# A change to a kernel

A Trainium2 kernel in raw Bass. Each change is traced through the code before it is run; then its result is given, and at the end why.

## The inputs

From the reference program:

~~~python
kernel_name = 'mk_flamingo_gated_d1_seqx_r4_173a1c'
~~~

The reference program's inputs, by name, type and shape:

~~~text
x: float32 [2, 1024, 256]
ctx_1024: float32 [2, 154, 256]
mask_BxS2_bf1: bool [2, 154]
g_xattn: float32 [1]
g_ffn: float32 [1]
L0_xattn_Wq: float32 [256, 256]
L0_xattn_bq: float32 [256]
L0_xattn_Wk: float32 [256, 256]
L0_xattn_bk: float32 [256]
L0_xattn_Wv: float32 [256, 256]
L0_xattn_bv: float32 [256]
L0_xattn_Wo: float32 [256, 256]
L0_xattn_bo: float32 [256]
L0_ffn_Wg: float32 [256, 8]
L0_ffn_W1: float32 [8, 256, 1024]
L0_ffn_b1: float32 [8, 1024]
L0_ffn_W2: float32 [8, 1024, 256]
L0_ffn_b2: float32 [8, 256]
~~~

## The kernel

This version passes the check below. Parts that the changes do not touch are left out, as marked.

~~~python
from contextlib import ExitStack
import concourse.bass as bass
import numpy as np
from concourse import mybir
P = 128
F32, F16, I32, U8 = mybir.dt.float32, mybir.dt.float16, mybir.dt.int32, mybir.dt.uint8
ALU = mybir.AluOpType
ACT = mybir.ActivationFunctionType
AX_X = mybir.AxisListType.X
N_HEADS = 16
TOP_K = 2
EPS = 1e-5
RSQRT_MAGIC = 0x5F3759DF
MASKED = -10000.0
TILES_PER_UNIT = 2
def build(nc, x, ctx, mask, g_xattn, g_ffn, wq, bq, wk, bk, wv, bv, wo, bo, wg, w1, b1, w2, b2, out):
    B, L, D = x.shape
    S = ctx.shape[1]
    E = wg.shape[1]
    F = w1.shape[2]
    N = B * L
    T = N // P
    HD = D // N_HEADS
    VC = 32
    B2_ROWS = 33
    KC = D // P
    NPAIR = N_HEADS // 2
    UT = TILES_PER_UNIT * P
    U = N // UT
    UNITS_PER_BATCH = L // UT
    S2 = S - P
    SP = P + 32
    FC = F // P
    NT = (N * TOP_K + E * (P - 1)) // P
    TAB = (NT + 7) // 8 * 8
    W_CHUNK = 1024
    W_SCALE = 64.0
    PLACES = 8
    LEAD = 3
    EXPERTS_PER_LOAD = 8
    assert D == 256 and HD == 16 and 0 < S2 <= 32 and E == 8
    ROW_ONE = 96
    ROW_MAX = 97
    ROWS = ROW_MAX + N_HEADS
    SCORE_SCALE = 1.0 / float(np.sqrt(HD))
    MASK_ADDEND = MASKED / SCORE_SCALE
    x_t = x.rearrange("b l d -> (b l) d").rearrange("(t p) d -> p t d", p=P)
    out_t = out[0:N, :].rearrange("(t p) d -> p t d", p=P)
    xn2_dram = nc.dram_tensor("xn2_scratch", [N, D + E], F32).ap()
    xn2_t = xn2_dram.rearrange("(t p) d -> p t d", p=P)
    es = ExitStack()
    with es:
        def sb(name, shape, dt=F32):
            return es.enter_context(nc.sbuf_tensor(name, shape, dt))
        def sem(name):
            return es.enter_context(nc.semaphore(name))
# ... lines 57 to 64 left out
        Z = sb("Z", [P, T, E])
# ... lines 66 to 81 left out
            stats1 = sb("stats1", [P, T, 6])
            var1, newton1, half_bits1 = sb("var1", [P, T]), sb("newton1", [P, T]), sb("half_bits1", [P, T], I32)
# ... lines 84 to 92 left out
        with ExitStack() as es_tail:
            outer, es = es, es_tail
            WT_qo = sb("WT_qo", [P, 2, KC, D])
            outT = sb("outT", [P, 2, 2 * UT])
            attn, attnT = sb("attn", [P, 2, D]), sb("attnT", [P, 2, KC, P])
            xn2 = attn
            xn2T = attnT
            stats, mv = sb("stats", [P, 2, 6]), sb("mv", [P, 2, 2])
            var, rstd, newton = sb("var", [P, 2]), sb("rstd", [P, 2]), sb("newton", [P, 2])
            half_bits = sb("half_bits", [P, 2], I32)
            recip = sb("recip", [P, 2, N_HEADS])
            with ExitStack() as es_attn:
                es = es_attn
                kst = sb("kst", [P, B, NPAIR, 2, SP], F16)
                kst_late.append(sb("kst_late1", [P, NPAIR, 2 * (SP - P)], F16))
                v_a.append(sb("v_a1", [P, N_HEADS, VC]))
# ... lines 109 to 111 left out
                mv1, rstd1 = sb("mv1", [P, T, 2]), sb("rstd1", [P, T])
# ... lines 113 to 121 left out
                before, ones = sb("before", [P, P], F16), sb("ones", [P, P], F16)
# ... lines 123 to 143 left out
        bank = [es.enter_context(nc.psum_tensor(f"bank{i}", [P, 512], F32)) for i in range(8)]
        XT_BANKS, Y_BANKS, H_BANKS = bank[4:6], bank[6:8], bank[0:4]
        K_BANKS, V_BANKS = bank[6:8], (bank[3], bank[2])
        S2_BANKS, PV_BANKS, A_BANK, Q_BANK, S1_BANKS = bank[0:2], bank[2:4], bank[4], bank[5], bank[6:8]
        x_loaded = [sem(f"x_loaded{u}") for u in range(U)]
# ... lines 149 to 153 left out
        w_turned, wT_made, b1_turned, b1_made = sem("w_turned"), sem("wT_made"), sem("b1_turned"), sem("b1_made")
        kv_filled, kv_made, mask_made = sem("kv_filled"), sem("kv_made"), sem("mask_made")
        kst_sp_landed, kst_pool_landed = sem("kst_sp_landed"), sem("kst_pool_landed")
        v_made, ctx_late_made, kst_late_made = sem("v_made"), sem("ctx_late_made"), sem("kst_late_made")
        bo_gated = sem("bo_gated")
        dve_step = sem("dve_step")
        ln1_done, x_biased = sem("ln1_done"), sem("x_biased")
        pv_evac = sem("pv_evac")
        a_filled, a_evac, q_filled, q_high, q_free = sem("a_filled"), sem("a_evac"), sem("q_filled"), sem("q_high"), sem("q_free")
        qst_landed = [sem(f"qst_landed{i}") for i in range(3)]
        max_landed = [sem(f"max_landed{i}") for i in range(3)]
        s1_filled, rowmax_done, negmax_done = sem("s1_filled"), sem("rowmax_done"), sem("negmax_done")
        s2_filled, exp_done, pv_done = sem("s2_filled"), sem("exp_done"), sem("pv_done")
        x2_done, ln2_done = sem("x2_done"), sem("ln2_done")
# ... lines 168 to 180 left out
        h_used, y_made, scattered = sem("h_used"), sem("y_made"), sem("scattered")
        def x_unit(u):
            return X_early[:, 2 * u:2 * u + 2, :] if u < 2 else X_late[:, 2 * u - 4:2 * u - 2, :]
        ITEMS = NPAIR + 2
        FRAMES = range(U + 2)
        def live(u):
            return 0 <= u < U
        A_USES = [("xT", 0), ("xT", 1), ("maxT", 0), ("xT", 2)]
        A_USES += [(k, u + d) for u in FRAMES for k, d in (("xn2T", -2), ("outT", -1), ("attnT", -1), ("maxT", 1), ("xT", 3)) if live(u + d)]
        Q_USES = [("q", 0), ("q", 1), ("q", 2)]
# ... lines 191 to 193 left out
        EARLY, LATE = slice(0, T - TILES_PER_UNIT), slice(T - TILES_PER_UNIT, T)
        TAB_BANK = bank[6]
        QST_PER_USE, MAX_PER_USE = 12 * 16, 2 * 16
        KST_SP, KST_POOL = 16 * 8, 16 * 16
        def item_heads(i):
            return ("pair", i - 1 - i // 5) if i % 5 else ("late", i // 5)
# ... lines 200 to 204 left out
        SETUP_CHUNKS = 4
        W_SLOTS = {u: ((0, 3, 7), (0, 3, 6, 8))[u % 2] if u < U else () for u in FRAMES}
        w_steps = [(u, i) for u in FRAMES for i in W_SLOTS[u]]
        assert len(w_steps) == len(chunks) - SETUP_CHUNKS
        bias_at = {SETUP_CHUNKS - 1: 0, **{SETUP_CHUNKS + w_steps.index((u - 1, W_SLOTS[u - 1][0])): u for u in range(1, U)}}
        def max_items(u, i):
            return [(u + 1, NPAIR + 2 * i + k) for k in range(2)] if i < 4 else [(u + 2, 2 * (i - 6) + k) for k in range(2)] if i >= 6 else []
        def stack_keys(engine, grp, src, rs, landed):
            for r in rs:
                row = 32 * grp + 16 * (r % 2)
                engine.dma_start(kst[row:row + 16, :, r // 2:NPAIR:4, r % 2, 0:S],
                                 src[16 * r:16 * r + 16, :, :, :].rearrange("p b c s -> p (b c) s")).then_inc(landed, 16)
        def send_query_high(engine, v, groups=(0, 2)):
            for grp in groups:
                for r in range(4):
                    engine.dma_start(qst[v % 3][32 * grp:32 * grp + 32, r:NPAIR:4, :],
                                     qh[32 * r:32 * r + 32, :, :]).then_inc(qst_landed[v % 3], 16)
        def send_query_low(engine, v):
            for r in range(4):
                engine.dma_start(qst[v % 3][32:64, r:NPAIR:4, :],
                                 ql[32 * r:32 * r + 32, :, :]).then_inc(qst_landed[v % 3], 16)
        block = es.enter_context(nc.Block())
        @block.sync
        def _(sp):
            sp.dma_start(ctx_a[:, :, :], ctx[:, 0:P, :].rearrange("b s d -> s b d")).then_inc(ctx_loaded, 16)
            sp.dma_start(ctx_b[:, :, :], ctx[:, P:S, :].rearrange("b s d -> s b d")).then_inc(ctx_loaded, 16)
            sp.dma_start(x_unit(0), x_t[:, 0:2, :]).then_inc(x_loaded[0], 16)
            for n, w, loaded in ((0, wq, wq_loaded), (2, wv, wv_loaded), (3, wo, wo_loaded)):
                sp.dma_start(W_nat[:, n, :, :], w.rearrange("(c p) d -> p c d", p=P)).then_inc(loaded, 16)
            for u in range(1, 4):
                sp.dma_start(x_unit(u), x_t[:, 2 * u:2 * u + 2, :]).then_inc(x_loaded[u], 16)
            sp.wait_ge(kst_zeroed, 2)
            sp.wait_ge(kv_made, 2 * KC - 1)
# ... lines 238 to 245 left out
            for u in range(4, U):
                sp.dma_start(x_unit(u), x_t[:, 2 * u:2 * u + 2, :]).then_inc(x_loaded[u], 16)
            def send_maxima(v):
                sp.wait_ge(a_evac, a_nth["maxT", v])
                for j in range(2):
                    sp.dma_start(qst[v % 3][ROW_MAX:ROWS, :, j * P:(j + 1) * P],
                                 negmaxT[16 * j:16 * j + 16, :].unsqueeze(1).broadcast_to([16, NPAIR, P])
                                 ).then_inc(max_landed[v % 3], 16)
            def send_query(v):
                sp.wait_ge(q_high, v + 1)
                if v >= 3:
                    sp.wait_ge(s2_filled, ITEMS * (v - 2))
                send_query_high(sp, v)
                sp.wait_ge(q_free, q_nth["q", v])
                send_query_low(sp, v)
# ... lines 261 to 263 left out
            for u in FRAMES:
                if live(u + 1):
                    send_maxima(u + 1)
                if live(u - 1):
                    v = u - 1
                    sp.wait_ge(ln2_done, v + 1)
                    sp.dma_start(xn2_t[:, 2 * v:2 * v + 2, 0:D], xn2[:, :, :]).then_inc(xn2_stored, 16)
                    sp.dma_start(out_t[:, 2 * v:2 * v + 2, :], x_unit(v)).then_inc(x2_stored, 16)
                    if v == 0:
                        sp.dma_start(out[N:N + P, :], X_early[:, 0, :]).then_inc(x2_stored, 16)
                if live(u + 3):
                    send_query(u + 3)
            for n, tiles in enumerate((EARLY, LATE)):
                sp.wait_ge(gates_made, n + 1)
                sp.dma_start(xn2_t[:, tiles, D:D + E], gate_rows[:, tiles, :]).then_inc(gates_stored, 16)
            sp.wait_ge(x2_stored, 16 * (U + 1))
        @block.gpsimd
        def _(pool):
            nc.gpsimd.memset(ident[:, :], 0.0).then_inc(ident_zeroed, 1)
            nc.gpsimd.memset(pad_mask[:, :], 1.0).then_inc(ident_zeroed, 1)
            pool.wait_ge(ident_zeroed, 2)
            nc.gpsimd.affine_select(out=ident[:, :], in_=ident[:, :], compare_op=ALU.not_equal, fill=1.0, base=0,
# ... lines 286 to 292 left out
            for b in range(B):
                nc.gpsimd.memset(kst[:, b, :, :, :], 0.0).then_inc(kst_zeroed, 1)
            pool.wait_ge(kst_zeroed, B)
            for b in range(B):
# ... lines 297 to 299 left out
            def load(n):
                src = chunks[n][0]
                dst = W_stage[n % 2][:, :]
                if len(src.shape) == 3:
                    dst = dst.rearrange("p (c d) -> p c d", c=4)
                pool.dma_start(dst, src).then_inc(w_staged[n % 2], 16)
            pool.wait_ge(x_loaded[0], 16)
            load(0)
            pool.wait_ge(kst_zeroed, 2)
            pool.wait_ge(kv_made, 2 * KC - 1)
            stack_keys(pool, 1, kh, range(8), kst_pool_landed)
            pool.wait_ge(kv_made, 2 * KC)
            stack_keys(pool, 2, kl, range(8), kst_pool_landed)
            load(1)
            pool.wait_ge(select_made, B)
            nc.gpsimd.memset(b2_stage[:, :], 0.0).then_inc(b2_zeroed, 1)
            pool.wait_ge(b2_zeroed, 1)
            for n, (_, high, low) in enumerate(chunks):
                if n in bias_at:
                    u = bias_at[n]
                    pool.wait_ge(bo_gated, 1)
                    pool.wait_ge(ln1_done, u + 1)
                    nc.gpsimd.tensor_tensor(x_unit(u), x_unit(u),
                                            bias_o[:, :].unsqueeze(1).broadcast_to([P, 2, D]), ALU.add).then_inc(x_biased, 1)
                if n < SETUP_CHUNKS:
                    pool.wait_ge(w_high, n + 1)
                    nc.gpsimd.tensor_tensor(low, W_stage[n % 2][:, :], high, ALU.subtract).then_inc(w_setup_ready, 1)
                if n + 2 < len(chunks):
                    if n < SETUP_CHUNKS:
                        pool.wait_ge(w_setup_ready, n + 1)
                    else:
                        pool.wait_ge(w_ready, n + 1 - SETUP_CHUNKS)
                    load(n + 2)
            pool.wait_ge(pv_done, ITEMS * U)
            nc.gpsimd.memset(ones[:, :], 1.0).then_inc(consts2_made, 1)
            nc.gpsimd.memset(before[:, :], 1.0).then_inc(consts2_made, 1)
            pool.wait_ge(consts2_made, 2)
            nc.gpsimd.affine_select(out=before[:, :], in_=before[:, :], compare_op=ALU.is_gt, fill=0.0, base=0,
                                    pattern=[[1, P]], channel_multiplier=-1).then_inc(consts2_made, 1)
            exact = dict(allow_small_or_imprecise_dtypes=True)
            nc.gpsimd.iota(iota_slot[:, :], pattern=[[1, P]], base=0, channel_multiplier=0, **exact).then_inc(consts2_made, 1)
            nc.gpsimd.iota(iota_tile[:, :], pattern=[[1, TAB]], base=0, channel_multiplier=0, **exact).then_inc(consts2_made, 1)
            nc.gpsimd.iota(token_no[:, :], pattern=[[0, TOP_K], [P, T]], base=1, channel_multiplier=1, **exact).then_inc(consts2_made, 1)
            nc.gpsimd.iota(spare_row[:, :], pattern=[[0, 1]], base=N + 1, channel_multiplier=1, **exact).then_inc(consts2_made, 1)
            def gather(t):
                if t >= 3:
                    pool.wait_ge(xt_filled, t - 2)
                    pool.wait_ge(gate_weighed, t - 2)
                nc.gpsimd.indirect_dma_start(out=xg[t % 3][:, :], out_offset=None, in_=xn2_dram,
                                             in_offset=bass.IndirectOffsetOnAxis(ap=gather_tab[:, t:t + 1], axis=0)
                                             ).then_inc(gathered[t % 3], 16)
            def scatter(t):
                pool.wait_ge(y_made, t + 1)
                if t >= 1:
                    pool.wait_ge(scattered, 16 * t)
                nc.gpsimd.indirect_dma_start(out=out, out_offset=bass.IndirectOffsetOnAxis(ap=scatter_tab[:, t:t + 1], axis=0),
                                             in_=y_sb[t % 3][:, :], in_offset=None, compute_op=ALU.add).then_inc(scattered, 16)
            pool.wait_ge(xn2_stored, 16 * U)
            pool.wait_ge(gates_stored, 32)
# ... lines 359 to 370 left out
        BIAS_DMAS = 6
        @block.scalar
        def _(act):
# ... lines 374 to 378 left out
            def weights_high(n):
                if n == E * KC:
                    act.wait_ge(x2_stored, 16 * 3)
                    act.wait_ge(b2_made, 1)
                act.wait_ge(w_staged[n % 2], 16 * (n // 2 + 1))
                ins = nc.scalar.activation(chunks[n][1], W_stage[n % 2][:, :], ACT.Copy, scale=W_SCALE)
                if n < SETUP_CHUNKS:
                    ins = nc.scalar.activation(W_stage[n % 2][:, :], W_stage[n % 2][:, :], ACT.Copy, scale=W_SCALE)
                ins.then_inc(w_high, 1)
            def evacuate_values(v, n):
                act.wait_ge(pv_done, ITEMS * v + 5 * (n + 1))
                if v >= 1:
                    act.wait_ge(q_filled, q_nth["outT", v - 1])
                nc.scalar.activation(outT[:, n, :], PV_BANKS[n][:, :], ACT.Copy).then_inc(pv_evac, 1)
            def evacuate_x(v):
                act.wait_ge(a_filled, a_nth["xT", v])
                if v >= 1:
                    act.wait_ge(q_filled, q_nth["q", v - 1])
                nc.scalar.activation(xnT[:, :, :].rearrange("p c t -> p (c t)"), A_BANK[:, :], ACT.Copy).then_inc(a_evac, 1)
            def query_high(v):
                act.wait_ge(q_filled, q_nth["q", v])
                if v >= 1:
                    act.wait_ge(qst_landed[(v - 1) % 3], QST_PER_USE * ((v - 1) // 3 + 1))
                for c in range(KC):
                    ins = nc.scalar.activation(qh[:, c, :], Q_BANK[:, c * UT:(c + 1) * UT], ACT.Identity, bias=bias_q[:, c:c + 1])
                ins.then_inc(q_high, 1)
            def evacuate_maxima(v):
                act.wait_ge(a_filled, a_nth["maxT", v])
                if v >= 1:
                    act.wait_ge(max_landed[(v - 1) % 3], MAX_PER_USE * ((v - 1) // 3 + 1))
                nc.scalar.activation(negmaxT[:, :], A_BANK[0:2 * N_HEADS, 0:P], ACT.Copy).then_inc(a_evac, 1)
# ... lines 410 to 413 left out
            for n, dst in enumerate((WT_kv[:, 0, :, :], WT_qo[:, 0, :, :])):
                act.wait_ge(w_turned, n + 1)
                nc.scalar.activation(dst.rearrange("p c d -> p (c d)"), bank[2 + n][:, :], ACT.Copy).then_inc(wT_made, 1)
            act.dma_start(gates[:, 0:1], g_xattn.partition_broadcast(P)).then_inc(bias_loaded, 16)
            act.dma_start(gates[:, 1:2], g_ffn.partition_broadcast(P)).then_inc(bias_loaded, 16)
# ... lines 419 to 427 left out
            for n, dst in enumerate((WT_kv[:, 1, :, :], WT_qo[:, 1, :, :])):
                act.wait_ge(w_turned, n + 3)
                nc.scalar.activation(dst.rearrange("p c d -> p (c d)"), bank[n][:, :], ACT.Copy).then_inc(wT_made, 1)
            act.wait_ge(bias_loaded, 16 * BIAS_DMAS)
            nc.scalar.activation(tanh_g[:, :], gates[:, :], ACT.Tanh).then_inc(tanh_made, 1)
# ... lines 433 to 446 left out
            for u in FRAMES:
                for i in range(ITEMS):
# ... lines 449 to 475 left out
                        ins.then_inc(early_marked, 1)
                    if i == 1 and live(u - 2):
                        v = u - 2
                        act.wait_ge(q_filled, q_nth["logits", v])
                        nc.scalar.activation(Z[:, 2 * v:2 * v + 2, :].rearrange("p j e -> p (j e)"), Q_BANK[:, 0:2 * E],
                                             ACT.Exp, scale=-1.0).then_inc(q_free, 1)
                    if i == 4 and live(u - 1):
                        v = u - 1
                        act.wait_ge(a_filled, a_nth["attnT", v])
                        if v >= 1:
                            act.wait_ge(q_filled, q_nth["logits", v - 1])
                        nc.scalar.activation(attnT[:, :, :, :].rearrange("p j c t -> p (j c t)"), A_BANK[:, :], ACT.Copy).then_inc(a_evac, 1)
                    if i == 5 and live(u + 1):
# ... lines 489 to 497 left out
            def to_high(t):
                act.wait_ge(xt_filled, t + 1)
                if t >= 3:
                    act.wait_ge(h_filled, 2 * (t - 2))
                nc.scalar.activation(xh[t % 3][:, :], XT_BANKS[t % 2][:, 0:KC * P], ACT.Copy).then_inc(xh_made, 1)
            act_expert = [act.alloc_register(f"act_expert{t}") for t in range(TAB)]
            def load_experts(t):
                act.reg_load(act_expert[t:t + EXPERTS_PER_LOAD], expert_col[0:1, t:t + EXPERTS_PER_LOAD])
# ... lines 506 to 529 left out
        def _(dve):
            steps = [0]
            def step(ins):
                steps[0] += 1
                ins.then_inc(dve_step, 1)
                dve.wait_ge(dve_step, steps[0])
            two_ones = float(np.array([1.0, 1.0], np.float16).view(np.float32)[0])
            for i in range(3):
                nc.vector.memset(qst[i][ROW_ONE:ROW_ONE + 1, :, :].bitcast(F32), two_ones)
            nc.vector.memset(ctxT[:, :, :, S:SP], 0.0)
            def row_moments(src, stats, mv, var, rstd, half_bits):
                for j in range(2 * len(src)):
                    ins = nc.vector.bn_stats(stats[:, j, :], src[j // 2][:, j % 2, :])
                step(ins)
                for j in range(2 * len(src)):
                    ins = nc.vector.bn_aggr(mv[:, j, :], stats[:, j, :])
                step(ins)
                step(nc.vector.tensor_scalar(var[:, :], mv[:, :, 1], EPS, None, ALU.add))
                step(nc.vector.tensor_scalar(half_bits[:, :], var[:, :].bitcast(I32), 1, None, ALU.logical_shift_right))
                nc.vector.tensor_scalar(var[:, :], var[:, :], -0.5, None, ALU.mult)
                step(nc.vector.tensor_scalar(rstd[:, :].bitcast(I32), half_bits[:, :], -1, RSQRT_MAGIC, ALU.mult, ALU.add))
            def refine_rstd(times, var, rstd, newton):
                for _ in range(times):
                    step(nc.vector.tensor_tensor(newton[:, :], rstd[:, :], rstd[:, :], ALU.mult))
                    step(nc.vector.tensor_tensor(newton[:, :], newton[:, :], var[:, :], ALU.mult))
                    step(nc.vector.scalar_tensor_tensor(out=rstd[:, :], in0=newton[:, :], scalar=1.5, in1=rstd[:, :], op0=ALU.add, op1=ALU.mult))
            def normalise(dst, src, mv, rstd):
                for j in range(2):
                    ins = nc.vector.tensor_scalar(dst[:, j, :], src[:, j, :], mv[:, j, 0:1], rstd[:, j:j + 1], ALU.subtract, ALU.mult)
                return ins
            def layernorm1(v):
                if v >= 1:
                    dve.wait_ge(q_filled, q_nth["q", v - 1])
                normalise(xn, x_unit(v), mv1[:, 2 * v:2 * v + 2, :], rstd1[:, 2 * v:2 * v + 2]).then_inc(ln1_done, 1)
            def weigh_values(j, src):
                values = src[:, :].rearrange("p (h c) -> p h c", c=VC)
                step(nc.vector.reciprocal(recip[:, j, :].unsqueeze(2), values[:, :, HD:HD + 1]))
                return nc.vector.tensor_tensor(attn[:, j, :].rearrange("p (h d) -> p h d", h=N_HEADS), values[:, :, 0:HD],
                                               recip[:, j, :].unsqueeze(2).broadcast_to([P, N_HEADS, HD]), ALU.mult)
            def first_norm(units):
                for u in units:
                    dve.wait_ge(x_loaded[u], 16)
                tiles = slice(2 * units[0], 2 * units[-1] + 2)
                row_moments([x_unit(u) for u in units], stats1[:, tiles, :], mv1[:, tiles, :], var1[:, tiles], rstd1[:, tiles], half_bits1[:, tiles])
                refine_rstd(3, var1[:, tiles], rstd1[:, tiles], newton1[:, tiles])
            def query_low(v):
                dve.wait_ge(q_high, v + 1)
                if v >= 1:
                    dve.wait_ge(qst_landed[(v - 1) % 3], QST_PER_USE * ((v - 1) // 3 + 1))
                for c in range(KC):
                    ins = nc.vector.scalar_tensor_tensor(out=ql[:, c, :], in0=Q_BANK[:, c * UT:(c + 1) * UT], scalar=bias_q[:, c:c + 1],
                                                         in1=qh[:, c, :], op0=ALU.add, op1=ALU.subtract)
                ins.then_inc(q_free, 1)
            def reduce_maxima(v, n):
                g = 2 * NPAIR * v + n
                dve.wait_ge(s1_filled, g + 1)
                nc.vector.reduce_max(rowmax[:, 2 * n:2 * n + 2],
                                     S1_BANKS[g % 2][:, 0:2 * S].rearrange("p (a s) -> p a s", a=2),
                                     AX_X).then_inc(rowmax_done, 1)
            def negate_maxima(v):
                dve.wait_ge(rowmax_done, 2 * NPAIR * (v + 1))
                if v >= 1:
                    dve.wait_ge(a_filled, a_nth["maxT", v - 1])
                nc.vector.tensor_scalar(negmax[:, :], rowmax[:, :], -1.0, None, ALU.mult).then_inc(negmax_done, 1)
            def rank_experts(tiles):
                n = tiles.stop - tiles.start
                step(nc.vector.tensor_scalar(Z[:, tiles, :], Z[:, tiles, :], 1.0, None, ALU.add))
# ... lines 597 to 604 left out
                nc.vector.tensor_scalar(chosen16[:, E * tiles.start:E * tiles.stop], rank[:, tiles, :].rearrange("p t e -> p (t e)"),
                                        float(TOP_K), None, ALU.is_lt).then_inc(chosen_made, 1)
                nc.vector.tensor_scalar(gate_rows[:, tiles, :], sig[:, tiles, :], tanh_g[:, 1:2], 1.0 / W_SCALE, ALU.mult, ALU.mult).then_inc(gates_made, 1)
                for j in range(TOP_K):
                    ins = nc.vector.tensor_scalar(chosen[:, j, tiles, :], rank[:, tiles, :], float(j), None, ALU.is_equal)
                step(ins)
            def find_places(tiles):
                n = tiles.stop - tiles.start
                at = bank[0][:, E * tiles.start:E * tiles.stop].rearrange("p (t e) -> p t e", e=E)
# ... lines 614 to 626 left out
                else:
                    step(ins)
            def mark_tokens(j, tiles):
                for t in range(tiles.start, tiles.stop):
                    n = j * T + t
                    ins = nc.vector.tensor_scalar(at_place[:, n, :], iota_slot[:, :], place_f[:, j, t:t + 1], token_no[:, n:n + 1],
                                                  ALU.is_equal, ALU.mult)
                return ins
            def weights_low(n):
                if n == E * KC:
                    dve.wait_ge(kst_late_made, 1)
                if n == len(chunks) - 4:
                    dve.wait_ge(pv_done, ITEMS * UNITS_PER_BATCH)
                dve.wait_ge(w_high, n + 1)
                _, high, low = chunks[n]
                nc.vector.scalar_tensor_tensor(out=low, in0=W_stage[n % 2][:, :], scalar=W_SCALE, in1=high,
                                               op0=ALU.mult, op1=ALU.subtract).then_inc(w_ready, 1)
# ... lines 644 to 658 left out
            row = slice(ROW_ONE, ROW_ONE + 1)
            nc.vector.tensor_scalar(mask_h[row, :], mask_f[row, :], -MASK_ADDEND, MASK_ADDEND, ALU.mult, ALU.add).then_inc(mask_row_made, 1)
            dve.wait_ge(ctxT0_made, 1)
            dve.wait_ge(ctxT1_made, 1)
# ... lines 663 to 685 left out
            dve.wait_ge(tanh_made, 1)
            nc.vector.tensor_scalar(bias_o[:, :], bias_o[:, :], tanh_g[:, 0:1], None, ALU.mult).then_inc(bo_gated, 1)
            step(nc.vector.tensor_scalar(bias_v_pad[:, :], bias_v[:, :], pad_mask[:, 0:1], None, ALU.mult))
            dve.wait_ge(kv_filled, 3)
# ... lines 690 to 713 left out
            query_low(2)
            for u in FRAMES:
                for i in range(ITEMS):
                    for v, n in max_items(u, i):
                        if live(v):
                            reduce_maxima(v, n)
                    if u == 0 and i == 5:
                        first_norm(list(range(4, U)))
                    if u == 1 and i == 0:
                        last = slice(B2_ROWS - 1, B2_ROWS)
                        b2_low = b2x[last, :, :].bitcast(F16).rearrange("p e d -> p (e d)")
                        step(nc.vector.memset(b2_rows[:, :], 0.0))
                        nc.vector.memset(b2_rows[0:1, :], 1.0)
                        nc.vector.memset(b2_rows[last, :], 1.0)
# ... lines 728 to 736 left out
                        dve.wait_ge(a_filled, a_nth["outT", v])
                        weigh_values(0, A_BANK).then_inc(a_evac, 1)
                        dve.wait_ge(q_filled, q_nth["outT", v])
                        weigh_values(1, Q_BANK).then_inc(q_free, 1)
                    if i == 4 and live(u + 3):
                        layernorm1(u + 3)
                    if i == 5 and live(u - 1):
                        v = u - 1
                        dve.wait_ge(q_filled, q_nth["wo", v])
                        dve.wait_ge(x_biased, v + 1)
                        unit = x_unit(v).rearrange("p j d -> p (j d)")
                        nc.vector.scalar_tensor_tensor(out=unit, in0=Q_BANK[:, :], scalar=tanh_g[:, 0:1], in1=unit,
                                                       op0=ALU.mult, op1=ALU.add).then_inc(q_free, 1)
                        dve.wait_ge(q_free, q_nth["wo", v])
                        row_moments([x_unit(v)], stats, mv, var, rstd, half_bits)
                    if i == 6 and live(u - 1):
                        refine_rstd(2, var, rstd, newton)
                    if i == 7 and live(u - 1):
                        v = u - 1
                        refine_rstd(1, var, rstd, newton)
                        dve.wait_ge(a_filled, a_nth["attnT", v])
                        normalise(xn2, x_unit(v), mv, rstd).then_inc(ln2_done, 1)
                    if i == 8 and live(u + 3):
                        query_low(u + 3)
                    if i >= 1 and i - 1 in W_SLOTS[u]:
                        weights_low(SETUP_CHUNKS + w_steps.index((u, i - 1)))
# ... lines 763 to 798 left out
            dve.wait_ge(tab_filled, 1)
            nc.vector.tensor_scalar(gather_tab[:, :], TAB_BANK[:, 0:TAB], -1.0, 0.0, ALU.add, ALU.max).then_inc(gather_made, 1)
            step(nc.vector.reduce_sum(expert_f[:, :], past[0:1, :, :], AX_X))
            nc.vector.tensor_scalar(expert_col[:, :], expert_f[:, :], float(E - 1), None, ALU.min).then_inc(experts_made, 1)
            nc.vector.tensor_tensor(expert_hot[:, :, :], begun[:, :, :], past[:, :, :], ALU.subtract)
            nc.vector.tensor_scalar(empty[:, :], TAB_BANK[:, 0:TAB], 0.0, None, ALU.is_equal)
            step(nc.vector.tensor_scalar(token_m1[:, :], TAB_BANK[:, 0:TAB], -1.0, None, ALU.add))
            nc.vector.scalar_tensor_tensor(out=scatter_tab[:, :], in0=empty[:, :], scalar=spare_row[:, 0:1], in1=token_m1[:, :],
                                           op0=ALU.mult, op1=ALU.add).then_inc(scatter_made, 1)
            def to_low(t):
                dve.wait_ge(xh_made, t + 1)
                if t >= 3:
                    dve.wait_ge(gate_picked, t - 2)
                nc.vector.tensor_tensor(xl[t % 3][:, :], XT_BANKS[t % 2][:, 0:KC * P], xh[t % 3][:, :], ALU.subtract).then_inc(xl_made, 1)
                nc.vector.tensor_tensor(gate_sel[t % 3][:, :], xg[t % 3][:, D:D + E], expert_hot[:, t, :], ALU.mult).then_inc(gate_weighed, 1)
                dve.wait_ge(gate_weighed, t + 1)
                nc.vector.reduce_sum(gate_tab[:, t:t + 1], gate_sel[t % 3][:, :], AX_X).then_inc(gate_picked, 1)
            def split_h(s):
                dve.wait_ge(gelu_done, s + 1)
                if s >= 4:
                    dve.wait_ge(h_used, s - 3)
                nc.vector.tensor_copy(hh[s % 4][:, :], h32[s % 4][:, :]).then_inc(hh_made, 1)
                dve.wait_ge(hh_made, s + 1)
                nc.vector.tensor_tensor(hl[s % 4][:, :], h32[s % 4][:, :], hh[s % 4][:, :], ALU.subtract).then_inc(hl_made, 1)
            def weigh_y(t):
                dve.wait_ge(h_used, 2 * t + 2)
                dve.wait_ge(gate_picked, t + 1)
                if t >= 3:
                    dve.wait_ge(scattered, 16 * (t - 2))
                nc.vector.tensor_scalar(y_sb[t % 3][:, :], Y_BANKS[t % 2][:, 0:D], gate_tab[:, t:t + 1], None, ALU.mult).then_inc(y_made, 1)
            to_low(0)
            for s in range(2 * NT):
# ... lines 831 to 840 left out
        def _(pe):
# ... lines 842 to 848 left out
            def turn_weights(which, dst):
                for c in range(KC):
                    for o in range(KC):
                        ins = nc.tensor.transpose(dst[:, c * D + o * P:c * D + (o + 1) * P], W_nat[:, which, o, c * P:(c + 1) * P], ident[:, :])
                ins.then_inc(w_turned, 1)
# ... lines 854 to 865 left out
            def a_use(kind, v):
                n = a_nth[kind, v]
                if n >= 2:
                    pe.wait_ge(a_evac, n - 1)
            def q_use(kind, v):
                n = q_nth[kind, v]
                if n >= 2:
                    pe.wait_ge(q_free, n - 1)
# ... lines 874 to 906 left out
            def turn_values(j, dst):
                for q in range(4):
                    ins = nc.tensor.transpose(dst[:, q * P:(q + 1) * P], outT[:, q // 2, q % 2 * UT + j * P:q % 2 * UT + (j + 1) * P], ident[:, :])
                return ins
            def turn_x(v):
                a_use("xT", v)
                pe.wait_ge(ln1_done, v + 1)
                for c in range(KC):
                    for j in range(2):
                        ins = nc.tensor.transpose(A_BANK[:, c * UT + j * P:c * UT + (j + 1) * P], xn[:, j, c * P:(c + 1) * P], ident[:, :])
                ins.then_inc(a_filled, 1)
            def query(v):
                q_use("q", v)
                pe.wait_ge(a_evac, a_nth["xT", v])
                for c in range(KC):
                    for k in range(KC):
                        ins = nc.tensor.matmul(Q_BANK[:, c * UT:(c + 1) * UT], WT_qo[:, 0, k, c * P:(c + 1) * P], xnT[:, k, :], start=(k == 0), stop=(k == KC - 1))
                ins.then_inc(q_filled, 1)
            def turn_maxima(v):
                a_use("maxT", v)
                pe.wait_ge(negmax_done, v + 1)
                nc.tensor.transpose(A_BANK[0:2 * N_HEADS, 0:P], negmax[:, :], ident[:, :]).then_inc(a_filled, 1)
            turn_x(0)
            pe.wait_ge(wT_made, 2)
            query(0)
            pe.wait_ge(wv_loaded, 16)
# ... lines 933 to 937 left out
            pe.wait_ge(bias_loaded, 16 * BIAS_DMAS)
            pe.wait_ge(wT_made, 3)
            nc.tensor.transpose(bank[0][:, 0:E * FC], b1_nat[:, :], ident[0:E * FC, 0:E * FC]).then_inc(b1_turned, 1)
            for n in range(2 * NPAIR):
# ... lines 942 to 957 left out
            for u in FRAMES:
                for i in range(ITEMS):
                    if i == 0 and live(u - 1):
                        softmax_v(ITEMS * u - 1)
                    if live(u):
# ... lines 963 to 969 left out
                        if g == 0:
                            pe.wait_ge(kst_late_made, 1)
                            pe.wait_ge(b1_made, 1)
                            pe.wait_ge(wT_made, 4)
                        dst = S2_BANKS[g % 2]
                        if kind == "pair":
# ... lines 976 to 1008 left out
                        v = u - 1
                        a_use("outT", v)
                        pe.wait_ge(pv_evac, 2 * v + 2)
                        turn_values(0, A_BANK).then_inc(a_filled, 1)
                        q_use("outT", v)
                        turn_values(1, Q_BANK).then_inc(q_filled, 1)
                    if i == 4 and live(u - 1):
                        v = u - 1
                        a_use("attnT", v)
                        pe.wait_ge(q_free, q_nth["outT", v])
                        for j in range(2):
                            for c in range(KC):
                                ins = nc.tensor.transpose(A_BANK[:, (j * KC + c) * P:(j * KC + c + 1) * P], attn[:, j, c * P:(c + 1) * P], ident[:, :])
                        ins.then_inc(a_filled, 1)
                    if i == 5 and live(u - 1):
                        v = u - 1
                        q_use("wo", v)
                        pe.wait_ge(a_evac, a_nth["attnT", v])
                        for j in range(2):
                            for c in range(KC):
                                ins = nc.tensor.matmul(Q_BANK[:, j * D:(j + 1) * D], attnT[:, j, c, :], WT_qo[:, 1, c, :], start=(c == 0), stop=(c == KC - 1))
                        ins.then_inc(q_filled, 1)
                    if i == 5 and live(u + 1):
                        turn_maxima(u + 1)
                    if i == 6 and live(u + 3):
                        turn_x(u + 3)
                    if i == 7 and live(u + 3):
                        query(u + 3)
                    if u == U and i == 6:
                        pe.wait_ge(consts2_made, 3)
# ... lines 1039 to 1061 left out
            def turn(t):
                pe.wait_ge(gathered[t % 3], 16 * (t // 3 + 1))
                if t >= 2:
                    pe.wait_ge(xl_made, t - 1)
                for c in range(KC):
                    ins = nc.tensor.transpose(XT_BANKS[t % 2][:, c * P:(c + 1) * P], xg[t % 3][:, c * P:(c + 1) * P], ident[:, :])
                ins.then_inc(xt_filled, 1)
            pe_expert = [pe.alloc_register(f"pe_expert{t}") for t in range(TAB)]
            def load_experts(t):
                pe.reg_load(pe_expert[t:t + EXPERTS_PER_LOAD], expert_col[0:1, t:t + EXPERTS_PER_LOAD])
            def w1_at(e, m):
                aps = [W1[:, v, bass.ds(e, 1), (c * F + m * P) * 2:(c * F + (m + 1) * P) * 2].bitcast(F16).rearrange("p o f -> p (o f)")
                       for c in range(KC) for v in range(2)]
                for ap in aps:
                    pe.lower_ap(ap, for_matmul_weights=True)
                return aps
            def b2_at(e):
                row = b2x[:, bass.ds(e, 1), :].bitcast(F16).rearrange("p o d -> p (o d)")
                pe.lower_ap(row)
                return row
            def w2_at(e, m):
                both = [W2[:, v, bass.ds(e, 1), m * D * 2:(m + 1) * D * 2].bitcast(F16).rearrange("p o d -> p (o d)") for v in range(2)]
                for ap in both:
                    pe.lower_ap(ap)
                return both
# ... lines 1087 to 1140 left out
            def first_half(h):
                for m in range(FC // 2 * (h % 2), FC // 2 * (h % 2 + 1)):
                    layer1(h // 2, m, w1_at(expert[h // 2], m))
            def second_half(h):
                for m in range(FC // 2 * (h % 2), FC // 2 * (h % 2 + 1)):
                    row = b2_at(expert[h // 2]) if m == 0 else None
                    layer2(h // 2, m, w2_at(expert[h // 2], m), row)
# ... lines 1148 to 1154 left out
_INS = ["x", "ctx_1024", "mask_BxS2_bf1", "g_xattn", "g_ffn", "L0_xattn_Wq", "L0_xattn_bq", "L0_xattn_Wk", "L0_xattn_bk",
        "L0_xattn_Wv", "L0_xattn_bv", "L0_xattn_Wo", "L0_xattn_bo", "L0_ffn_Wg", "L0_ffn_W1", "L0_ffn_b1", "L0_ffn_W2", "L0_ffn_b2"]
def kernel(**inputs):
# ... lines 1158 to 1163 left out
    for name in _INS:
# ... lines 1165 to 1168 left out
        args.append(nc.dram_tensor(f"in_{name}", a.shape, _mybir.dt.from_np(a.dtype), kind="ExternalInput").ap())
    B, L, D = inputs["x"].shape
    args.append(nc.dram_tensor("out_rows", (B * L + P, D), _mybir.dt.float32, kind="ExternalOutput").ap())
# ... lines 1172 to 1175 left out
~~~

## The check

Each version is built for the chip and then run in the instruction-level simulator with its race detector on. The run must end, and the outputs must be finite and agree with the reference within bounds. A version can fail by a data race, a semaphore race, a deadlock, NaN or inf, wrong values, a read of memory that it has not written, or a refusal by the build. The simulator fills memory that was never written with NaN and refuses most reads of bytes that still belong to an earlier tile. The race detector takes semaphore waits and drains, with what follows from them, as order. Queue order serves between TensorE's matmuls and transposes, except in the row-tile case below; on another engine it does not order a compute instruction's write after an earlier compute instruction's read, whatever the distance. It also counts as data races, when nothing orders them, two engines on one PSUM bank and 32-partition quadrant, reads included; two matmuls from different row tiles of one tiling mode into one bank and quadrant; and two Pool instructions in which different Q7 cores both read or both write the same 16 partitions, the cores being counted from each operand's start partition. A wait on an engine's compute instruction covers its earlier compute instructions. Most reads of SBUF or PSUM bytes last written under another tensor's name are refused, padding included.

## Change 1, to the kernel above

~~~diff
--- before.py
+++ after.py
@@ -98,8 +98,7 @@
             xn2 = attn
             xn2T = attnT
             stats, mv = sb("stats", [P, 2, 6]), sb("mv", [P, 2, 2])
-            var, rstd, newton = sb("var", [P, 2]), sb("rstd", [P, 2]), sb("newton", [P, 2])
-            half_bits = sb("half_bits", [P, 2], I32)
+            var, rstd, neg_half = sb("var", [P, 2]), sb("rstd", [P, 2]), sb("neg_half", [P, 2])
             recip = sb("recip", [P, 2, N_HEADS])
             with ExitStack() as es_attn:
                 es = es_attn
@@ -158,6 +157,8 @@
         bo_gated = sem("bo_gated")
         dve_step = sem("dve_step")
         ln1_done, x_biased = sem("ln1_done"), sem("x_biased")
+        moments1_made, var1_made, rstd1_made = sem("moments1_made"), sem("var1_made"), sem("rstd1_made")
+        moments_made, var_made, rstd_made = sem("moments_made"), sem("var_made"), sem("rstd_made")
         pv_evac = sem("pv_evac")
         a_filled, a_evac, q_filled, q_high, q_free = sem("a_filled"), sem("a_evac"), sem("q_filled"), sem("q_high"), sem("q_free")
         qst_landed = [sem(f"qst_landed{i}") for i in range(3)]
@@ -314,7 +315,28 @@
             pool.wait_ge(select_made, B)
             nc.gpsimd.memset(b2_stage[:, :], 0.0).then_inc(b2_zeroed, 1)
             pool.wait_ge(b2_zeroed, 1)
+            def second_rstd(v):
+                pool.wait_ge(moments_made, v + 1)
+                nc.gpsimd.tensor_scalar(var[:, :], mv[:, :, 1], EPS, None, ALU.add).then_inc(var_made, 1)
+                pool.wait_ge(var_made, v + 1)
+                nc.gpsimd.tensor_tensor(rstd[:, :], var[:, :], neg_half[:, :], ALU.pow).then_inc(rstd_made, 1)
+            def first_rstd(v):
+                pool.wait_ge(moments1_made, v - 3)
+                tiles = slice(2 * v, 2 * v + 2)
+                nc.gpsimd.tensor_scalar(var1[:, tiles], mv1[:, tiles, 1], EPS, None, ALU.add).then_inc(var1_made, 1)
+                pool.wait_ge(var1_made, v - 2)
+                nc.gpsimd.tensor_tensor(rstd1[:, tiles], var1[:, tiles], neg_half[:, :], ALU.pow).then_inc(rstd1_made, 1)
             for n, (_, high, low) in enumerate(chunks):
+                if n == SETUP_CHUNKS:
+                    pool.wait_ge(wT_made, 4)
+                    nc.gpsimd.memset(neg_half[:, :], -0.5).then_inc(var1_made, 1)
+                    pool.wait_ge(var1_made, 1)
+                if n >= SETUP_CHUNKS:
+                    u, i = w_steps[n - SETUP_CHUNKS]
+                    if i == W_SLOTS[u][1] and u + 4 < U:
+                        first_rstd(u + 4)
+                    if i == next(j for j in W_SLOTS[u] if j >= 6) and u >= 1:
+                        second_rstd(u - 1)
                 if n in bias_at:
                     u = bias_at[n]
                     pool.wait_ge(bo_gated, 1)
@@ -341,6 +363,7 @@
             nc.gpsimd.iota(iota_tile[:, :], pattern=[[1, TAB]], base=0, channel_multiplier=0, **exact).then_inc(consts2_made, 1)
             nc.gpsimd.iota(token_no[:, :], pattern=[[0, TOP_K], [P, T]], base=1, channel_multiplier=1, **exact).then_inc(consts2_made, 1)
             nc.gpsimd.iota(spare_row[:, :], pattern=[[0, 1]], base=N + 1, channel_multiplier=1, **exact).then_inc(consts2_made, 1)
+            second_rstd(U - 1)
             def gather(t):
                 if t >= 3:
                     pool.wait_ge(xt_filled, t - 2)
@@ -479,7 +502,7 @@
                         act.wait_ge(q_filled, q_nth["logits", v])
                         nc.scalar.activation(Z[:, 2 * v:2 * v + 2, :].rearrange("p j e -> p (j e)"), Q_BANK[:, 0:2 * E],
                                              ACT.Exp, scale=-1.0).then_inc(q_free, 1)
-                    if i == 4 and live(u - 1):
+                    if i == 5 and live(u - 1):
                         v = u - 1
                         act.wait_ge(a_filled, a_nth["attnT", v])
                         if v >= 1:
@@ -537,13 +560,14 @@
             for i in range(3):
                 nc.vector.memset(qst[i][ROW_ONE:ROW_ONE + 1, :, :].bitcast(F32), two_ones)
             nc.vector.memset(ctxT[:, :, :, S:SP], 0.0)
-            def row_moments(src, stats, mv, var, rstd, half_bits):
+            def row_moments(src, stats, mv):
                 for j in range(2 * len(src)):
                     ins = nc.vector.bn_stats(stats[:, j, :], src[j // 2][:, j % 2, :])
                 step(ins)
                 for j in range(2 * len(src)):
                     ins = nc.vector.bn_aggr(mv[:, j, :], stats[:, j, :])
-                step(ins)
+                return ins
+            def guess_rstd(mv, var, rstd, half_bits):
                 step(nc.vector.tensor_scalar(var[:, :], mv[:, :, 1], EPS, None, ALU.add))
                 step(nc.vector.tensor_scalar(half_bits[:, :], var[:, :].bitcast(I32), 1, None, ALU.logical_shift_right))
                 nc.vector.tensor_scalar(var[:, :], var[:, :], -0.5, None, ALU.mult)
@@ -560,6 +584,8 @@
             def layernorm1(v):
                 if v >= 1:
                     dve.wait_ge(q_filled, q_nth["q", v - 1])
+                if v >= 4:
+                    dve.wait_ge(rstd1_made, v - 3)
                 normalise(xn, x_unit(v), mv1[:, 2 * v:2 * v + 2, :], rstd1[:, 2 * v:2 * v + 2]).then_inc(ln1_done, 1)
             def weigh_values(j, src):
                 values = src[:, :].rearrange("p (h c) -> p h c", c=VC)
@@ -570,7 +596,8 @@
                 for u in units:
                     dve.wait_ge(x_loaded[u], 16)
                 tiles = slice(2 * units[0], 2 * units[-1] + 2)
-                row_moments([x_unit(u) for u in units], stats1[:, tiles, :], mv1[:, tiles, :], var1[:, tiles], rstd1[:, tiles], half_bits1[:, tiles])
+                step(row_moments([x_unit(u) for u in units], stats1[:, tiles, :], mv1[:, tiles, :]))
+                guess_rstd(mv1[:, tiles, :], var1[:, tiles], rstd1[:, tiles], half_bits1[:, tiles])
                 refine_rstd(3, var1[:, tiles], rstd1[:, tiles], newton1[:, tiles])
             def query_low(v):
                 dve.wait_ge(q_high, v + 1)
@@ -717,8 +744,10 @@
                     for v, n in max_items(u, i):
                         if live(v):
                             reduce_maxima(v, n)
-                    if u == 0 and i == 5:
-                        first_norm(list(range(4, U)))
+                    if i == 2 and 4 <= u + 4 < U:
+                        v = u + 4
+                        dve.wait_ge(x_loaded[v], 16)
+                        row_moments([x_unit(v)], stats1[:, 2 * v:2 * v + 2, :], mv1[:, 2 * v:2 * v + 2, :]).then_inc(moments1_made, 1)
                     if u == 1 and i == 0:
                         last = slice(B2_ROWS - 1, B2_ROWS)
                         b2_low = b2x[last, :, :].bitcast(F16).rearrange("p e d -> p (e d)")
@@ -740,7 +769,7 @@
                         weigh_values(1, Q_BANK).then_inc(q_free, 1)
                     if i == 4 and live(u + 3):
                         layernorm1(u + 3)
-                    if i == 5 and live(u - 1):
+                    if i == 6 and live(u - 1):
                         v = u - 1
                         dve.wait_ge(q_filled, q_nth["wo", v])
                         dve.wait_ge(x_biased, v + 1)
@@ -748,12 +777,10 @@
                         nc.vector.scalar_tensor_tensor(out=unit, in0=Q_BANK[:, :], scalar=tanh_g[:, 0:1], in1=unit,
                                                        op0=ALU.mult, op1=ALU.add).then_inc(q_free, 1)
                         dve.wait_ge(q_free, q_nth["wo", v])
-                        row_moments([x_unit(v)], stats, mv, var, rstd, half_bits)
-                    if i == 6 and live(u - 1):
-                        refine_rstd(2, var, rstd, newton)
-                    if i == 7 and live(u - 1):
+                        row_moments([x_unit(v)], stats, mv).then_inc(moments_made, 1)
+                    if i == 8 and live(u - 1):
                         v = u - 1
-                        refine_rstd(1, var, rstd, newton)
+                        dve.wait_ge(rstd_made, v + 1)
                         dve.wait_ge(a_filled, a_nth["attnT", v])
                         normalise(xn2, x_unit(v), mv, rstd).then_inc(ln2_done, 1)
                     if i == 8 and live(u + 3):
@@ -1012,7 +1039,7 @@
                         turn_values(0, A_BANK).then_inc(a_filled, 1)
                         q_use("outT", v)
                         turn_values(1, Q_BANK).then_inc(q_filled, 1)
-                    if i == 4 and live(u - 1):
+                    if i == 5 and live(u - 1):
                         v = u - 1
                         a_use("attnT", v)
                         pe.wait_ge(q_free, q_nth["outT", v])
@@ -1020,7 +1047,9 @@
                             for c in range(KC):
                                 ins = nc.tensor.transpose(A_BANK[:, (j * KC + c) * P:(j * KC + c + 1) * P], attn[:, j, c * P:(c + 1) * P], ident[:, :])
                         ins.then_inc(a_filled, 1)
-                    if i == 5 and live(u - 1):
+                    if i == 5 and live(u + 1):
+                        turn_maxima(u + 1)
+                    if i == 6 and live(u - 1):
                         v = u - 1
                         q_use("wo", v)
                         pe.wait_ge(a_evac, a_nth["attnT", v])
@@ -1028,8 +1057,6 @@
                             for c in range(KC):
                                 ins = nc.tensor.matmul(Q_BANK[:, j * D:(j + 1) * D], attnT[:, j, c, :], WT_qo[:, 1, c, :], start=(c == 0), stop=(c == KC - 1))
                         ins.then_inc(q_filled, 1)
-                    if i == 5 and live(u + 1):
-                        turn_maxima(u + 1)
                     if i == 6 and live(u + 3):
                         turn_x(u + 3)
                     if i == 7 and live(u + 3):
~~~

### Trace

1. Hunks in order.
 - Tail allocations: `newton`, `half_bits` go, `neg_half` [P,2] F32 comes.
 - Six new semaphores.
 - Pool: `second_rstd`, `first_rstd`, a `neg_half` memset, calls inside the chunk loop.
 - Pool: `second_rstd(U - 1)` after the iotas.
 - ACT: evacuation of attnT from i=4 to i=5.
 - DVE: `row_moments` split, `guess_rstd` new, `layernorm1` waits `rstd1_made` for v>=4, `first_norm` rewired.
 - DVE: one unit's moments at i=2 of frames with u+4<U; wo addition i=5 to 6; normalise i=7 to 8.
 - PE: attnT i=4 to 5, maxT now before wo, wo i=5 to 6.

2. Sizes. `len(w_steps) == len(chunks) - SETUP_CHUNKS` with U=8 gives 4*3+4*4 = 28 slots and 32 chunks, agreeing with `n == E * KC` = 16 for the W2 start. U=8 and T=16 are used below. The semaphore total on the printed names is below the 256 on the core, of which some are reserved.

3. Does the order of A bank uses still match `A_USES`? A frame lists xn2T, outT, attnT, maxT, xT. PE now issues attnT at i=5, maxT at i=5 after it, xT at i=6. `a_use("maxT", v)` waits for attnT's evacuation; ACT's attnT block at i=5 precedes the printed `if i == 5 and live(u + 1)`. The counted order is kept. wo touches Q_BANK only, so its place after maxT does not disturb A_BANK.

4. Q bank: outT, then wo at i=6, then q at i=7. `q_use("wo")` waits for the outT consumption, whose `q_free` DVE gives before i=4. q(u+3) waits for wo's `q_free` from DVE at i=6. The Q_USES tail is left out, but the relative order of issue is unchanged.

5. Can PE, ACT, DVE and Pool form a ring in frame u=1? PE i=5 fills attnT after DVE's weighing; ACT i=5 evacuates; PE i=6 fills wo; DVE i=6 adds, takes moments, and `moments_made` becomes 1. Pool, at chunk (1,6), has already passed `w_ready` for (1,3), given by DVE at i=4, so it runs `second_rstd(0)` and `rstd_made` becomes 1. DVE i=7 does weights_low for (1,6), whose load was issued at Pool's (1,0). DVE i=8 passes. For an even frame, second_rstd precedes chunk (2,7), whose weights_low is at i=8 and whose load was issued at (2,0). No ring appears.

6. Last trip, v=7: Pool calls `second_rstd(7)` after `pool.wait_ge(pv_done, ITEMS * U)` and the constants. The last softmax_v is at i=0 of PE's frame U. DVE in frame 8 gives `moments_made` = 8 at i=6 without needing Pool's constants on printed lines, then waits `rstd_made` 8 at i=8. PE's `consts2_made` wait at i=6 is met before second_rstd. Calls in the loop cover u=1..7, that is v=0..6, so eight increments in all.

7. First-norm counts. The memset makes `var1_made` 1. For v=4, u=0: `moments1_made` >= 1, then `var1_made` reaches v-2 = 2, then `rstd1_made` 1 = v-3. For v=7: 4, 5, 4. DVE gives moments at i=2 of frames 0..3; Pool consumes at slot 3. `layernorm1(4)` is called in frame 1 at i=4 and waits `rstd1_made` >= 1; setup only reaches layernorm1(2) by the order of `A_USES`. Each semaphore has one incrementing engine, and each Pool wait follows its own increment.

8. Is any same-engine write left unordered after an earlier read, now that some `step` calls are gone? `stats` is rewritten in frame u+1 by bn_stats; its reader bn_aggr incremented `moments_made`, Pool waited on that, and DVE waited on `rstd_made` at i=8 before going on. Ordered. `mv` is read by Pool and by normalise. Pool's read precedes `rstd_made`. Normalise's `ln2_done` is on DVE, and the next frame's `step` waits on a later DVE instruction before bn_aggr, which covers it. Ordered.

9. `var` is rewritten by Pool for v+1 after pow(v) read it. The wait `moments_made` >= v+2 comes from DVE after it saw `rstd_made` >= v+1, which is pow(v)'s own completion. Closed. `rstd` is rewritten after the same wait, which covers DVE's normalise(v). Closed too. `neg_half` is only read after its memset, which `pool.wait_ge(var1_made, 1)` completes; this also meets the Trainium skill's GPSIMD page, on which consecutive Pool instructions are no barrier between cores.

10. `stats1` and `mv1` use a fresh tile range per unit. In `row_moments`, `step(ins)` stands between bn_stats and bn_aggr. `mv1` reaches `layernorm1` through `moments1_made`, Pool, `rstd1_made`. The bias addition writes x_unit(4) only after `ln1_done` >= 5, given by a DVE instruction later than the moments read. That closes the x race. `x_loaded[v]` is waited before the read.

11. Operands: Pool handles only SBUF tensors, all F32 [128,2], so the ban on PSUM for GpSimd is respected. `mv[:, :, 1]` is a strided [P,2] view. The Trainium skill does not say which ALU ops Pool has; `pow` is written as an elementwise two-tensor op of equal shapes. Value: (var+EPS)^-0.5 with a positive base, so finite and equal to what the Newton steps approached. Units 0..3 keep guess and three refinements, with the `step` after bn_aggr preserved inside `first_norm`.

12. Aliasing. `stats1` and `var1` are declared at a deeper indentation that ends before `es_tail`, so tail or attention tensors may take their bytes. Before, their last use was frame 0, i=5; now it reaches frame 3. Could `attn`, `recip` or others written from frame 1 share them? Lines 57 to 92 and 109 to 143 hold the offsets and are left out, so an overlap with a live tensor cannot be shown. `mv1` and `rstd1`, which cross engines for longest, sit in `es_attn`.

13. `neg_half` is written earlier than its neighbours, in frame 0. `pool.wait_ge(wT_made, 4)` holds it until every weight transpose has been evacuated, which covers the reads of `W_nat`. Whether another setup tensor lies there is on unseen lines.

14. Other moves: xn2 overwrites `attn` at i=8 after `a_filled` for attnT; the xn2 store waits `ln2_done`. ACT's W2 chunk 16 is slot (3,6) and waits `x2_stored` 48, reached by unit 1's store in frame 2. No delay becomes a cycle.

15. Forecast: every printed wait counts out, with no cycle and no unordered pair. The riskiest new access is Pool's pow over `var`, `neg_half` into `rstd`; `pool.wait_ge(moments_made, v + 1)` together with `dve.wait_ge(rstd_made, v + 1)` closes it. The remaining doubt is the longer life of `stats1` and `var1` over unseen offsets. The version is expected to pass.

Verdict before the run: it passes the check (chance of passing: 60 in 100).

### Result

The version passed the check. It also gave the right result on a Trainium2 chip.

## Why change 1 passed

A near version deadlocked:

~~~text
DeadlockException: Deadlock detected!
simulate(): machine quiescent with 25 timeline(s) still parked — deadlock:
  Core 0: DVE waits for PL, PL waits for DVE.
  Core 0: DVE is stuck at I-3262 (EventSemaphore, just before kernel.py:567): rstd_made (Sem144) is 0 and must be >= 1. PL I-389 (TensorTensor, kernel.py:341) would add 1, but comes 34 instructions after I-328, where PL is stuck; 7 more instructions would add to it.
  Core 0: PL is stuck at I-328 (DMACopy, kernel.py:307): w_ready (Sem170) is 5 and must be >= 6. DVE I-3266 (TensorScalarPtr, kernel.py:651) would add 1, but comes 3 instructions after I-3262, where DVE is stuck; 22 more instructions would add to it.
[cut]
~~~

From that version to this one (the hunks that bear on the fault; 11 others are left out):

~~~diff
--- before.py
+++ after.py
@@ -317,5 +316,26 @@
             nc.gpsimd.memset(b2_stage[:, :], 0.0).then_inc(b2_zeroed, 1)
             pool.wait_ge(b2_zeroed, 1)
+            def second_rstd(v):
+                pool.wait_ge(moments_made, v + 1)
+                nc.gpsimd.tensor_scalar(var[:, :], mv[:, :, 1], EPS, None, ALU.add).then_inc(var_made, 1)
+                pool.wait_ge(var_made, v + 1)
+                nc.gpsimd.tensor_tensor(rstd[:, :], var[:, :], neg_half[:, :], ALU.pow).then_inc(rstd_made, 1)
+            def first_rstd(v):
+                pool.wait_ge(moments1_made, v - 3)
+                tiles = slice(2 * v, 2 * v + 2)
+                nc.gpsimd.tensor_scalar(var1[:, tiles], mv1[:, tiles, 1], EPS, None, ALU.add).then_inc(var1_made, 1)
+                pool.wait_ge(var1_made, v - 2)
+                nc.gpsimd.tensor_tensor(rstd1[:, tiles], var1[:, tiles], neg_half[:, :], ALU.pow).then_inc(rstd1_made, 1)
             for n, (_, high, low) in enumerate(chunks):
+                if n == SETUP_CHUNKS:
+                    pool.wait_ge(wT_made, 4)
+                    nc.gpsimd.memset(neg_half[:, :], -0.5).then_inc(var1_made, 1)
+                    pool.wait_ge(var1_made, 1)
+                if n >= SETUP_CHUNKS:
+                    u, i = w_steps[n - SETUP_CHUNKS]
+                    if i == W_SLOTS[u][1] and u + 4 < U:
+                        first_rstd(u + 4)
+                    if i == next(j for j in W_SLOTS[u] if j >= 6) and u >= 1:
+                        second_rstd(u - 1)
                 if n in bias_at:
                     u = bias_at[n]
@@ -333,11 +353,4 @@
                         pool.wait_ge(w_ready, n + 1 - SETUP_CHUNKS)
                     load(n + 2)
-            nc.gpsimd.memset(newton[:, :], -0.5).then_inc(var_made, 1)
-            pool.wait_ge(var_made, 1)
-            for v in range(U):
-                pool.wait_ge(moments_made, v + 1)
-                nc.gpsimd.tensor_scalar(var[:, :], mv[:, :, 1], EPS, None, ALU.add).then_inc(var_made, 1)
-                pool.wait_ge(var_made, v + 2)
-                nc.gpsimd.tensor_tensor(rstd[:, :], var[:, :], newton[:, :], ALU.pow).then_inc(rstd_made, 1)
             pool.wait_ge(pv_done, ITEMS * U)
             nc.gpsimd.memset(ones[:, :], 1.0).then_inc(consts2_made, 1)
@@ -351,4 +364,5 @@
             nc.gpsimd.iota(token_no[:, :], pattern=[[0, TOP_K], [P, T]], base=1, channel_multiplier=1, **exact).then_inc(consts2_made, 1)
             nc.gpsimd.iota(spare_row[:, :], pattern=[[0, 1]], base=N + 1, channel_multiplier=1, **exact).then_inc(consts2_made, 1)
+            second_rstd(U - 1)
             def gather(t):
                 if t >= 3:
@@ -750,5 +770,5 @@
                     if i == 4 and live(u + 3):
                         layernorm1(u + 3)
-                    if i == 5 and live(u - 1):
+                    if i == 6 and live(u - 1):
                         v = u - 1
                         dve.wait_ge(q_filled, q_nth["wo", v])
@@ -758,11 +778,6 @@
                                                        op0=ALU.mult, op1=ALU.add).then_inc(q_free, 1)
                         dve.wait_ge(q_free, q_nth["wo", v])
-                        for j in range(2):
-                            ins = nc.vector.bn_stats(stats[:, j, :], x_unit(v)[:, j, :])
-                        step(ins)
-                        for j in range(2):
-                            ins = nc.vector.bn_aggr(mv[:, j, :], stats[:, j, :])
-                        ins.then_inc(moments_made, 1)
-                    if i == 7 and live(u - 1):
+                        row_moments([x_unit(v)], stats, mv).then_inc(moments_made, 1)
+                    if i == 8 and live(u - 1):
                         v = u - 1
                         dve.wait_ge(rstd_made, v + 1)
~~~

The new risk is a ring between Pool's weight stream and DVE. Pool's loop blocks on `pool.wait_ge(w_ready, n + 1 - SETUP_CHUNKS)`, which DVE feeds through `weights_low`, while DVE now blocks on `dve.wait_ge(rstd_made, v + 1)`, which Pool feeds.

In the near version Pool made every `rstd` after the whole chunk loop. The message shows the result. Pool is stuck at a load with `w_ready` 5 and needing 6, which is chunk n=9, step (1,6). DVE is stuck with `rstd_made` 0 and needing 1. The DVE `weights_low` that would give 6 comes 3 instructions after DVE's stuck point.

Here `if i == next(j for j in W_SLOTS[u] if j >= 6) and u >= 1:` calls `second_rstd(u - 1)` at the head of that same chunk. In frame 1 Pool has then passed only `w_ready` 5, given by (1,3) at DVE's i=4, and needs `moments_made` 1 from DVE's i=6. In frame 2 the call precedes the wait for (2,7) and has passed `w_ready` 9. Unit 7 is served after `pool.wait_ge(pv_done, ITEMS * U)`, which on the printed lines needs nothing that DVE does after its wait for `rstd_made` 8.

The rule is in the code: on an in-order queue, a producer must stand before any wait that its consumer's later instructions satisfy. Moving the normalise to i=8 appears to buy slack only (not run).

The trace in hindsight. The forecast was right. Step 5 decided it: it placed `second_rstd(0)` ahead of chunk (1,6)'s own `w_ready` wait, exactly where the near version stuck. Step 6 closed the last unit.

The message agrees with steps 2 and 6: 6 plus 22 more `w_ready` increments are 28 slots, and 1 plus 7 more `rstd_made` increments are eight.

Step 12 rested on left-out allocations, as did step 13's question of what shares `neg_half`'s bytes, and step 4 on the unseen Q_USES tail. The pass settles the longer life of `stats1` and `var1` in the checker; the build and the chip run settle that Pool accepts `pow`.

To carry over. When work moves to an engine whose queue already waits on the consumer for another stream, find the consumer's blocking wait. Check that the producer stands before every wait fed by instructions after that point, in a first, a middle and the last frame.
